# A change to a kernel

A Trainium2 kernel in Tile. Each change is traced through the code before it is run; then its result is given, and at the end why.

## The inputs

From the reference program:

~~~python
kernel_name = 'mk_seq_preln_d2_jaxref_r4_9938b0'
~~~

The reference program's inputs, by name, type and shape:

~~~text
L0_attn_x: float32 [4, 1024, 256]
L0_attn_W_qkv: float32 [256, 768]
L0_attn_W_out: float32 [256, 256]
L0_ffn_gate_w: float32 [256, 8]
L0_ffn_gate_b: float32 [8]
L0_ffn_rw1: float32 [8, 256, 512]
L0_ffn_rb1: float32 [8, 512]
L0_ffn_rw2: float32 [8, 256, 512]
L0_ffn_rb2: float32 [8, 512]
L0_ffn_rw3: float32 [8, 512, 256]
L0_ffn_rb3: float32 [8, 256]
L0_ffn_sw1: float32 [2, 256, 512]
L0_ffn_sb1: float32 [2, 512]
L0_ffn_sw2: float32 [2, 256, 512]
L0_ffn_sb2: float32 [2, 512]
L0_ffn_sw3: float32 [2, 512, 256]
L0_ffn_sb3: float32 [2, 256]
L1_attn_wq: float32 [256, 256]
L1_attn_bq: float32 [256]
L1_attn_wk: float32 [256, 256]
L1_attn_bk: float32 [256]
L1_attn_wv: float32 [256, 256]
L1_attn_bv: float32 [256]
L1_attn_wo: float32 [256, 256]
L1_attn_bo: float32 [256]
L1_attn_gamma: float32 [256]
L1_attn_beta: float32 [256]
L1_ffn_gate_w: float32 [256, 8]
L1_ffn_experts: float32 [8, 256, 256]
~~~

## The kernel

This version passes the check below. Parts that the changes do not touch are left out, as marked.

~~~python
from contextlib import ExitStack
import concourse.bass as bass
import concourse.tile as tile
from concourse import mybir
from concourse._compat import with_exitstack
from concourse.masks import make_identity
F32 = mybir.dt.float32
F32R = mybir.dt.float32r
BF16 = mybir.dt.bfloat16
I32 = mybir.dt.int32
U32 = mybir.dt.uint32
AF = mybir.ActivationFunctionType
ALU = mybir.AluOpType
AX = mybir.AxisListType
PSUM = bass.MemoryType.PSUM
P = 128
D = 256
NB = 4
S = 1024
NT = NB * S // P
UT = 4
UN = UT * P
NU = NT // UT
H = 16
DH = 16
WIN = 64
E = 8
FF = 512
NF = FF // P
CAP = S // E
RB_LOG = 8
RB = 1 << RB_LOG
RBLOCKS = 2 * NT * P // RB + E - 1
EPS = 1e-5
CLIP = 1e-6
NEG = -1e30
# ... lines 37 to 70 left out
):
    nc = tc.nc
    mm = nc.tensor.matmul
    const = ctx.enter_context(tc.tile_pool(name="const", bufs=1))
    small = ctx.enter_context(tc.tile_pool(name="small", bufs=3))
    env = {}
    def open_psum(stack, **tags):
        env["ps"] = {
            tag: (stack.enter_context(tc.tile_pool(name=f"ps_{tag}", bufs=bufs, space=PSUM, reuse_waits="tile")), banks)
            for tag, (banks, bufs) in tags.items()
        }
    def psum(tag):
        pool, banks = env["ps"][tag]
        return pool.tile([P, 512 * banks], F32, tag=tag, name=f"ps_{tag}")
    def two_banks():
        return psum("two")
    def y_bank():
        return psum("y")
    def one_bank():
        return psum("one")
    x_rows = x_in.rearrange("b s d -> (b s) d")
    out_rows = out.rearrange("b s d -> (b s) d")
    x_t = []
    for i in range(NT):
        xt = const.tile([P, D], F32, tag=f"x{i}", name=f"x{i}")
        nc.sync.dma_start(out=xt, in_=x_rows[i * P : (i + 1) * P, :])
        x_t.append(xt)
    ident = const.tile([P, P], F32, tag="ident", name="ident")
    make_identity(nc, ident)
    identb = const.tile([P, P], BF16, tag="identb", name="identb")
    make_identity(nc, identb)
    eps_t = const.tile([P, 1], F32, tag="eps", name="eps_t")
    nc.vector.memset(eps_t, EPS)
    Q_PARTS = (0, 0, 0, 1, 1, 2)
    K_PARTS = (0, 1, 2, 0, 1, 0)
    def inverse_root(dst, var):
        n = var.shape[1]
        def tiny(name, dtype=F32):
            return small.tile([P, n], dtype, tag=f"{name}{n}", name=name)
# ... lines 110 to 118 left out
    def statistics(tiles):
        n = len(tiles)
        mv = small.tile([P, n, 2], F32, tag="mvn", name="mvn")
        for j, t in enumerate(tiles):
            st = small.tile([P, 6], F32, tag="st", name="st")
            nc.vector.bn_stats(st, t)
            nc.vector.bn_aggr(mv[:, j, :], st)
        rstd = small.tile([P, n], F32, tag="rstdn", name="rstdn")
        inverse_root(rstd, mv[:, :, 1])
        return mv, rstd
    def transposed(tiles):
        tp = one_bank()
        for jj in range(2):
            for kc in range(2):
                nc.tensor.transpose(
                    tp[:, kc * D + jj * P : kc * D + (jj + 1) * P],
                    tiles[jj][:, kc * P : (kc + 1) * P],
                    ident,
                )
        return tp.rearrange("p (k t) -> p k t", k=2)
    def split_transposed(tiles, pool, bufs=None):
        n = len(tiles) * P
        xh = pool.tile([P, 2, n], F32R, tag="xh", name="xh", bufs=bufs)
        xl = pool.tile([P, 2, n], F32R, tag="xl", name="xl", bufs=bufs)
        for j2 in range(len(tiles) // 2):
            split_pair(xh, xl, j2, tiles)
        return xh, xl
    def split_pair(xh, xl, j2, tiles):
        src = transposed(tiles[2 * j2 : 2 * j2 + 2])
        hi = xh[:, :, j2 * D : (j2 + 1) * D]
        nc.scalar.copy(hi, src)
        nc.vector.tensor_tensor(xl[:, :, j2 * D : (j2 + 1) * D], src, hi.bitcast(F32), ALU.subtract)
    def mm3(dst, lhs, rhs, lcols, rcols, first=True, last=True):
        n = 0
        for kc in range(2):
            for a, b in ((0, 0), (0, 1), (1, 0)):
                mm(
                    dst,
                    lhsT=lhs[a][:, kc, lcols],
                    rhs=rhs[b][:, kc, rcols],
                    start=(first and n == 0),
                    stop=(last and n == 5),
                )
                n += 1
    def three_parts(dst, src, bias=None):
        left = env["p"].tile([P, 512], F32, tag="left3", name="left3", bufs=2)
        if bias is None:
            nc.scalar.copy(dst[:, 0], src)
            nc.vector.tensor_tensor(left, src, dst[:, 0], ALU.subtract)
        else:
            nc.scalar.activation(dst[:, 0], src, AF.Identity, bias=bias)
            nc.vector.scalar_tensor_tensor(left, src, bias, dst[:, 0], ALU.add, ALU.subtract)
        nc.scalar.copy(dst[:, 1], left)
        nc.gpsimd.tensor_tensor(dst[:, 2], left, dst[:, 1], ALU.subtract)
    def bf16_parts(dst, src):
        left = small.tile([P, src.shape[1]], F32, tag="left", name="left")[: src.shape[0]]
        nc.vector.tensor_copy(dst[:, 0], src)
        nc.vector.tensor_tensor(left, src, dst[:, 0], ALU.subtract)
        nc.vector.tensor_copy(dst[:, 1], left)
        nc.vector.tensor_tensor(dst[:, 2], left, dst[:, 1], ALU.subtract)
    def head_rows(pool, w, name):
        t = pool.tile([P, 2, D], F32, name=name)
        for r in range(4):
            nc.scalar.dma_start(
                out=t[32 * r : 32 * r + 32],
                in_=w.rearrange("(r g x) e -> r x g e", r=4, g=2)[r],
            )
        return t
    def scale_shift(dst, lo, hi):
        n = hi - lo
        mv = small.tile([P, n, 2], F32, tag=f"mv{n}", name="mv")
        for j in range(n):
            st = small.tile([P, 6], F32, tag="st", name="st")
            nc.vector.bn_stats(st, x_t[lo + j])
            nc.vector.bn_aggr(mv[:, j, :], st)
        inverse_root(dst[:, 0, lo:hi], mv[:, :, 1])
        nc.vector.scalar_tensor_tensor(
            dst[:, 1, lo:hi], mv[:, :, 0], -1.0, dst[:, 0, lo:hi], ALU.mult, ALU.mult
        )
    def normal(dst, i, st):
        nc.scalar.activation(
            dst, x_t[i], AF.Identity, bias=st[:, 1, i : i + 1], scale=st[:, 0, i : i + 1]
        )
    def normalised_context(oT):
        q = env["p"].tile([P, 2, 2, 2, 2, 32], F32, tag="oq", name="oq", bufs=2)
        nc.vector.transpose(q.rearrange("p a g s b c -> p (a g s b c)"), oT)
        rec = small.tile([P, 16, 1], F32, tag="recn", name="recn")
        flat = q.rearrange("p a g s b c -> p (a g s b) c")
        nc.vector.reciprocal(rec, flat[:, :, DH : DH + 1])
        o = env["p"].tile([P, 2, 2, 2, 2, DH], F32, tag="on", name="on", bufs=2)
# ... lines 209 to 216 left out
        cT = env["p"].tile([P, 2, P], F32, tag="cTn", name="cTn", bufs=2)
# ... lines 218 to 221 left out
    dram0 = ctx.enter_context(tc.tile_pool(name="d0", bufs=1, space=bass.MemoryType.DRAM))
    x_rout = dram0.tile([RBLOCKS * RB, D], F32, name="x_rout")
    y_rout = dram0.tile([RBLOCKS * RB, D], F32, name="y_rout")
    pick_row = const.tile([P, 2, NT], I32, tag="pick_row", name="pick_row")
    pick_gate = const.tile([P, 2, NT], F32, tag="pick_gate", name="pick_gate")
    stat_f = const.tile([P, 2, NT], F32, tag="stat_f", name="stat_f")
    lg = const.tile([P, NT, E], F32, tag="lg", name="lg")
    with ExitStack() as lc:
        wpool = lc.enter_context(tc.tile_pool(name="a0_w", bufs=1))
        pool = env["p"] = lc.enter_context(tc.tile_pool(name="a0", bufs=2))
        dram = lc.enter_context(tc.tile_pool(name="a0_d", bufs=2, space=bass.MemoryType.DRAM))
        open_psum(lc, two=(2, 2), one=(1, 4))
        VT = 2
        VN = VT * P
        NV = NT // VT
        w_hi = wpool.tile([P, 2, 3 * D], F32R, name="w_hi")
        w_lo = wpool.tile([P, 2, 3 * D], F32R, name="w_lo")
        for m in range(3):
            cols = slice(m * D, (m + 1) * D)
            raw = pool.tile([P, 2, D], F32, tag="xh", name="raw")
# ... lines 242 to 247 left out
        wo_t = head_rows(wpool, w_out, "wo0")
        gw = wpool.tile([P, 2, E], F32, name="gw")
        nc.scalar.dma_start(out=gw, in_=gate0_w.rearrange("(k p) e -> p k e", p=P))
        gb = wpool.tile([P, 1, E], F32, name="gb")
        nc.gpsimd.dma_start(out=gb[:, 0], in_=gate0_b.partition_broadcast(P))
        mask_q, mask_k = [], []
        for first in range(2):
            mq = wpool.tile([P, 2, 192], BF16, name=f"mask_q{first}")
# ... lines 256 to 264 left out
            mk = wpool.tile([P, 8, WIN], BF16, name=f"mask_k{first}")
# ... lines 266 to 280 left out
        for n in range(4):
            q_st.append(wpool.tile([P, H, VN], BF16, name=f"q0_st{n}"))
            kt = wpool.tile([P, H, WIN + VN], BF16, name=f"k0_st{n}")
            nc.gpsimd.memset(kt[96:], -1.0)
            k_st.append(kt)
            vt = wpool.tile([P, 2 * VT, H, 32], F32, name=f"v0_st{n}")
            nc.gpsimd.memset(vt.rearrange("p w h c -> p (w h) c")[:, :, DH:], 1.0)
            v_st.append(vt)
        zeros = wpool.tile([P, 1, D], F32, name="zeros")
        nc.gpsimd.memset(zeros, 0.0)
        ZB = RBLOCKS * RB // P // 6
        stat0 = wpool.tile([P, 2, NT], F32, name="stat0")
        def clear_rows(n: int):
            nc.sync.dma_start(
                out=x_rout[n * ZB * P : (n + 1) * ZB * P].rearrange("(j p) d -> p j d", p=P),
                in_=zeros.to_broadcast([P, ZB, D]),
            )
        def begins(u: int) -> bool:
            return u % (S // VN) == 0
        def prepare(u: int):
# ... lines 301 to 312 left out
            for j in range(VT):
                xn = pool.tile([P, D], F32, tag="xnu", name="xnu", bufs=2 * VT)
# ... lines 315 to 320 left out
            for m in range(2):
# ... lines 322 to 327 left out
                parts = pool.tile([P, 3, 2, VN], BF16, tag="parts", name="parts")
# ... lines 329 to 340 left out
            for m, parts_of in enumerate((Q_PARTS, K_PARTS)):
                scratch = dram.tile([3, D, VN], BF16, tag=f"qk{m}", name=f"qk{m}")
# ... lines 343 to 359 left out
        def maxima(u: int, j: int, n: int):
            q, k = q_st[u % 4], k_st[u % 4]
            if n == 0:
                tops[u, j] = small.tile([P, H], F32, tag="tops", name="tops")
# ... lines 364 to 386 left out
        def top_rows(u: int, j: int):
            q = q_st[u % 4]
            mp = small.tile([P, 3, H], BF16, tag="mp", name="mp")
            bf16_parts(mp, tops.pop((u, j)))
            yield
            ps = env["ps"]["one"][0].tile([3 * H, P], BF16, tag="one", name="mT_ps")
            nc.tensor.transpose(ps, mp.rearrange("p i h -> p (i h)"), identb)
            mT = small.tile([3 * H, P], BF16, tag="mT", name="mT")
            nc.scalar.copy(mT, ps)
            yield
            scratch = dram.tile([3, H, P], BF16, tag="m_d", name="m_d", bufs=4)
            nc.gpsimd.dma_start(out=scratch.rearrange("i h t -> (i h) t"), in_=mT)
            nc.gpsimd.dma_start(out=q[96:99, :, j * P : (j + 1) * P], in_=scratch)
        held = {}
        def weights(u: int, j: int, w: int):
# ... lines 402 to 418 left out
            pt = pool.tile([P, H, WIN], F32, tag="pT", name="pT", bufs=3)
            nc.scalar.activation(pt.rearrange("p h q -> p (h q)"), sc, AF.Exp)
            return pt
        def sums(u: int, j: int, pts):
            oT = one_bank()
            for w in range(2):
                for g in range(4):
                    for r in range(4):
                        mm(
                            oT[32 * r : 32 * r + 32, w * D + g * WIN : w * D + (g + 1) * WIN],
                            lhsT=v_st[u % 4][:, 2 * j + w, 4 * r + g],
                            rhs=pts[w][:, 4 * r + g],
                            start=True,
                            stop=True,
                        )
            yield
            cT = normalised_context(oT)
            yield
            y_ps = one_bank()
            for gp in range(2):
                mm(y_ps[:, :D], lhsT=cT[:, gp], rhs=wo_t[:, gp], start=(gp == 0), stop=(gp == 1))
            yield
            xt = x_t[u * VT + j]
            nc.vector.tensor_tensor(xt, xt, y_ps[:, :D], ALU.add)
            if j == VT - 1:
                streams.append(gate(u))
        def gate(u: int):
# ... lines 446 to 449 left out
            for j in range(VT):
                xn = pool.tile([P, D], F32, tag="xnu", name="xnu", bufs=2 * VT)
# ... lines 452 to 454 left out
            xT = pool.tile([P, 2, VN], F32, tag="left3", name="xT")
# ... lines 456 to 474 left out
        streams = []
        def step():
            for s in list(streams):
                if next(s, streams) is streams:
                    streams.remove(s)
# ... lines 480 to 497 left out
    with ExitStack() as lc:
        wpool = lc.enter_context(tc.tile_pool(name="f0_w", bufs=1))
        epool = lc.enter_context(tc.tile_pool(name="f0_e", bufs=2))
        pool = lc.enter_context(tc.tile_pool(name="f0", bufs=2))
        NE = E + 2
        open_psum(lc, two=(2, 2), one=(1, 2), y=(1, 2))
        def split(raw, hi, lo, engines=("vector", "vector"), scale=None):
            if scale is not None:
                nc.scalar.mul(raw, raw, scale)
            if engines[0] == "gpsimd":
                nc.gpsimd.tensor_scalar(hi, raw, 1.0, 0.0, ALU.mult, ALU.add)
            elif engines[0] == "scalar":
                nc.scalar.copy(hi, raw)
            else:
                nc.vector.tensor_copy(hi, raw)
            getattr(nc, engines[1]).tensor_tensor(lo, raw, hi.bitcast(F32), ALU.subtract)
        def load_expert(w1, w2, w3, engines, scale=None):
            parts = []
            for n, w in enumerate((w1, w2, w3)):
                shape = [P, 2, FF] if n < 2 else [P, NF, D]
                raw = epool.tile(shape, F32, tag=f"raw{n}", name="raw", bufs=1)
                nc.sync.dma_start(out=raw, in_=w)
                hi = epool.tile(shape, F32R, tag=f"hi{n}", name="hi")
                lo = epool.tile(shape, F32R, tag=f"lo{n}", name="lo")
                split(raw, hi, lo, engines[n], scale if n == 2 else None)
                parts.append((hi, lo))
            return parts
# ... lines 525 to 536 left out
        gp = gc.enter_context(tc.tile_pool(name="f0_g", bufs=1))
        b3_raw = gp.tile([3 * NE, D], F32, name="b3_raw")
# ... lines 539 to 541 left out
        b3 = wpool.tile([3 * NE, D], F32R, name="b3")
        b3_lo = gp.tile([3 * NE, D], F32, name="b3_lo")
# ... lines 544 to 547 left out
        bT = wpool.tile([P, NE, 2, NF], F32, name="bT")
        for n, (rb, sb) in enumerate(((rb1, sb1), (rb2, sb2))):
            b_raw = gp.tile([NE, FF], F32, tag="b_raw", name="b_raw")
# ... lines 551 to 561 left out
        bT_d = dram0.tile([E, P, 2 * NF], F32, name="bT_d")
# ... lines 563 to 566 left out
        def t3(name, dtype=F32):
            return gp.tile([P, NT, E], dtype, name=name)
        def t2(name):
            return gp.tile([P, NT, 1], F32, name=name)
        def wide(a):
            return a.to_broadcast([P, NT, E])
        down_i = wpool.tile([P, E], I32, name="down_i")
        nc.gpsimd.iota(down_i, pattern=[[-1, E]], base=E, channel_multiplier=0)
        down = wpool.tile([P, 1, E], F32, name="down")
        v.tensor_copy(down[:, 0, :], down_i)
        before = wpool.tile([P, P], BF16, name="before")
# ... lines 578 to 582 left out
        ones_b = wpool.tile([P, P], BF16, name="ones_b")
        nc.gpsimd.memset(ones_b, 1.0)
        block_i = wpool.tile([P, RBLOCKS], I32, name="block_i")
        nc.gpsimd.iota(block_i, pattern=[[1, RBLOCKS]], base=0, channel_multiplier=0)
        block = wpool.tile([P, RBLOCKS, 1], F32, name="block")
# ... lines 588 to 618 left out
        ps = one_bank()
# ... lines 620 to 628 left out
        step = 1
# ... lines 630 to 635 left out
        blocks_i = gp.tile([P, 1, E], I32, name="blocks_i")
        cnt = gp.tile([P, 1, E], F32, name="cnt")
# ... lines 638 to 640 left out
        ends = [gp.tile([P, 1, E], F32, name=f"ends{n}") for n in range(2)]
        v.tensor_copy(ends[0], blocks_i)
        first = gp.tile([P, 1, E], F32, name="first")
        v.tensor_scalar(first, ends[0], -1.0, None, ALU.mult)
        a, b = ends
        step = 1
# ... lines 647 to 652 left out
        first_row = gp.tile([P, 1, E], F32, name="first_row")
        v.tensor_scalar(first_row, first, float(RB), None, ALU.mult)
        v.tensor_tensor(row, row, first_row.to_broadcast([P, NT, E]), ALU.add)
        rows_f = gp.tile([P, 2, NT], F32, name="rows_f")
# ... lines 657 to 662 left out
        cmp = gp.tile([P, RBLOCKS, E], F32, name="cmp")
# ... lines 664 to 669 left out
        of_f = gp.tile([P, RBLOCKS], F32, name="of_f")
        v.tensor_reduce(of_f, cmp, AX.X, ALU.add)
        v.tensor_scalar(of_f, of_f, -1.0, None, ALU.add)
        block_of = wpool.tile([P, RBLOCKS], I32, name="block_of")
        v.tensor_copy(block_of, of_f)
        share = gp.tile([P, NT, NE], F32, name="share")
        nc.gpsimd.memset(share, 0.5)
        v.tensor_tensor(share[:, :, :E], both, pr, ALU.mult)
        sh = wpool.tile([P, NT, 3 * NE], F32R, name="sh")
# ... lines 679 to 682 left out
        spool = lc.enter_context(tc.tile_pool(name="f0_s", bufs=2))
        def hidden(w, x, bias, f, n, hi_engine):
            ps = two_banks()
            for m in range(2):
                mm3(ps[:, m * n : (m + 1) * n], w[m], x, slice(f * P, (f + 1) * P), slice(0, n))
            act = spool.tile([P, n], F32, tag="act", name="act")
            nc.scalar.activation(act, ps[:, :n], AF.Silu, bias=bias[:, 0, f : f + 1])
            glu = spool.tile([P, n], F32, tag="glu", name="glu")
            v.scalar_tensor_tensor(glu, ps[:, n : 2 * n], bias[:, 1, f : f + 1], act, ALU.add, ALU.mult)
            gh = spool.tile([P, n], F32R, tag=f"gh{n}", name="gh", bufs=3 * UN // n)
            gl = spool.tile([P, n], F32R, tag=f"gl{n}", name="gl", bufs=3 * UN // n)
            split(glu, gh, gl, (hi_engine, "vector"))
            return gh, gl
        no_rows = wpool.tile([1, 512], BF16, name="no_rows")
        nc.gpsimd.memset(no_rows, 0.0)
        def half(banks, j):
            return banks[j // 2][:, (j % 2) * D : (j % 2 + 1) * D]
        def outward(dst, g, w3, f, j, first, last):
            for t, (a, b) in enumerate(((0, 0), (0, 1), (1, 0))):
                mm(
                    dst,
                    lhsT=g[a][:, j * P : (j + 1) * P],
                    rhs=w3[b][:, f],
                    start=(first and t == 0),
                    stop=(last and t == 2),
                    skip_group_check=True,
                )
        chunks = [(e, f) for e in range(2) for f in range(NF)]
        for u in range(NU):
            tiles = []
            for j in range(UT):
                i = u * UT + j
                xn = spool.tile([P, D], F32, tag="xn", name="xn", bufs=2 * UT)
# ... lines 716 to 726 left out
            for n in chunks + [None]:
                g = None
                if n is not None:
                    e, f = n
                    g = (e, f, hidden(shared[e], x2, bT[:, E + e], f, UN, "scalar"))
                if waiting is not None:
                    if ys is None:
                        ys = [y_bank() for _ in range(2)]
# ... lines 735 to 745 left out
            shT = spool.tile([3 * NE, UN], F32R, tag="shT", name="shT")
# ... lines 747 to 759 left out
        def ready(j: int):
            e = nc.sync.value_load(block_of[0:1, j : j + 1], min_val=0, max_val=E - 1)
            one = bass.ds(e, 1)
            xr = pool.tile([P, RB // P, D], F32, tag="xr", name="xr")
# ... lines 764 to 766 left out
            bias = pool.tile([P, 2, NF], F32, tag="bias", name="bias")
# ... lines 768 to 778 left out
        def finish(j: int, w, gs):
            ps = y_bank()
            for k in range(RB // P):
                for f in range(NF):
                    outward(half([ps], k), gs[f], w[2], f, k, f == 0, f == NF - 1)
            y = spool.tile([P, RB // P, D], F32, tag="glu", name="y")
            nc.scalar.copy(y.rearrange("p k d -> p (k d)"), ps)
            nc.sync.dma_start(
                out=y_rout[j * RB : (j + 1) * RB].rearrange("(k p) d -> p k d", p=P), in_=y
            )
        now, waiting = ready(0), None
        for j in range(RBLOCKS):
            w, x2, bias = now
            gs = []
            for f in range(NF):
                gs.append(hidden(w, x2, bias, f, RB, "scalar"))
                if f == 0 and waiting is not None:
                    finish(*waiting)
                if f == 0 and j + 1 < RBLOCKS:
# ... lines 798 to 800 left out
    def gathered(i: int):
        ygs = []
        for k in range(2):
            yg = env["p"].tile([P, D], F32, tag="xnu", name="yg", bufs=UT)
            nc.gpsimd.indirect_dma_start(
                out=yg[:, :],
                out_offset=None,
                in_=y_rout[:, :],
                in_offset=bass.IndirectOffsetOnAxis(ap=pick_row[:, k, i : i + 1], axis=0),
            )
            ygs.append(yg)
        return ygs
    def combine(i: int, ygs):
        for k in range(2):
            nc.vector.scalar_tensor_tensor(
                x_t[i], ygs[k], pick_gate[:, k, i : i + 1], x_t[i], ALU.mult, ALU.add
            )
    f1 = ctx.enter_context(tc.tile_pool(name="f1", bufs=1))
    f1_d = ctx.enter_context(tc.tile_pool(name="f1_d", bufs=1, space=bass.MemoryType.DRAM))
    BE = NB * E
    TB = S // P
    xn_d = [f1_d.tile([S, D], F32, name=f"xn_d{b}") for b in range(NB)]
    y_d = [f1_d.tile([E * CAP, D], F32, name=f"y_d{b}") for b in range(NB)]
    gw1 = f1.tile([P, 2, E], F32, name="gw1")
    nc.sync.dma_start(out=gw1, in_=gate1_w.rearrange("(k p) e -> p k e", p=P))
    ones = f1.tile([P, P], F32, name="ones")
    nc.gpsimd.memset(ones, 1.0)
    stat3, gates = stat_f, lg
    slot_gate = f1.tile([P, BE], F32, name="slot_gate")
    slot_tok = f1.tile([P, BE], F32, name="slot_tok")
    slot_row = f1.tile([P, BE], I32, name="slot_row")
    streams = []
    def step():
        env["step"] += 1
        for s in list(streams):
            if next(s, streams) is streams:
                streams.remove(s)
    def steps(n: int):
        for _ in range(n):
            yield
    def turn(n=3, rank=1):
        env["tickets"] += 1
        ticket = (rank, env["tickets"])
        env["queue"].append(ticket)
        while env["step"] < env["free"] or min(env["queue"]) != ticket:
            yield
        env["queue"].remove(ticket)
        env["free"] = env["step"] + n
    def gates_of(u: int):
        i = u * UT
        yield from steps(env["lag"] // 2)
        scale_shift(stat3, i, i + UT)
        yield from steps(env["lag"])
        for j2 in range(UT // 2):
            tiles = []
            for j in (2 * j2, 2 * j2 + 1):
                xn = env["p"].tile([P, D], F32, tag="y", name="xn3", bufs=UT + 1)
                normal(xn, i + j, stat3)
                t = (i + j) % TB
                nc.sync.dma_start(out=xn_d[(i + j) // TB][t * P : (t + 1) * P], in_=xn)
                tiles.append(xn)
            yield
            yield from turn(2, 2)
            xT = env["p"].tile([P, 2, D], F32, tag="left3", name="xT3")
            nc.scalar.copy(xT, transposed(tiles))
            yield
            yield from turn(2, 2)
            ps = one_bank()
            for jj in range(2):
                for kc in range(2):
                    mm(
                        ps[:, jj * E : (jj + 1) * E],
                        lhsT=xT[:, kc, jj * P : (jj + 1) * P],
                        rhs=gw1[:, kc],
                        start=(kc == 0),
                        stop=(kc == 1),
                    )
            yield
            nc.vector.tensor_scalar(
                gates[:, i + 2 * j2 : i + 2 * j2 + 2],
                ps[:, : 2 * E].rearrange("p (j e) -> p j e", j=2),
                CLIP,
                None,
                ALU.max,
            )
        env["gated"] = u
    def choose(b0: int, b1: int):
        nb = b1 - b0
        n = nb * E
        g = gates[:, b0 * TB : b1 * TB]
        by_seq = g.rearrange("p (b t) e -> p b t e", b=nb)
        for _ in range(8):
            part = small.tile([P, nb, E], F32, tag=f"part{nb}", name="part")
            nc.vector.tensor_reduce(part, by_seq.rearrange("p b t e -> p b e t"), AX.X, ALU.add)
            yield
            yield from turn(2, 2)
            ps = one_bank()
            mm(ps[:, :n], lhsT=ones, rhs=part.rearrange("p b e -> p (b e)"), start=True, stop=True)
            yield
            rc = small.tile([P, nb, 1, E], F32, tag=f"rc{nb}", name="rc")
            nc.vector.reciprocal(rc[:, :, 0], ps[:, :n].rearrange("p (b e) -> p b e", b=nb))
            nc.vector.tensor_tensor(by_seq, by_seq, rc.to_broadcast([P, nb, TB, E]), ALU.mult)
            rsum = small.tile([P, nb * TB, 1], F32, tag=f"rsum{nb}", name="rsum")
# ... lines 904 to 909 left out
        by_tile = env["p"].tile([P, TB, n], F32, tag="left3", name="by_tile")
# ... lines 911 to 914 left out
        w = env["p"].tile([P, E, 2, D], F32, tag="raw1", name="w_e", bufs=1)
        nc.sync.dma_start(out=w, in_=experts.rearrange("e (k p) f -> p e k f", p=P))
        space = env["p"].tile([n, 3, S], F32, tag="raw0", name="space", bufs=1)
        cur, nxt, tops = space[:, 0], space[:, 1], space[:, 2].rearrange("n (k m) -> n k m", m=CAP)
        for hf in range(2):
            yield from turn(2, 2)
            ps = one_bank()
            for t in range(4):
                nc.tensor.transpose(ps[:n, t * P : (t + 1) * P], by_tile[:, 4 * hf + t, :], ident)
# ... lines 924 to 940 left out
        yield from turn(2, 2)
        ps = one_bank()
        nc.tensor.transpose(ps[:, :n], top_v, ident[:n, :n])
        nc.tensor.transpose(ps[:, n : 2 * n], top_f, ident[:n, :n])
        yield
        slots = slice(b0 * E, b1 * E)
# ... lines 947 to 950 left out
        for e in range(E):
            for b in range(b0, b1):
                while env["open"] >= env["most_open"]:
                    yield
                env["open"] += 1
                streams.append(expert(b, e, w[:, e]))
                yield
    def expert(b: int, e: int, w):
        n = b * E + e
        xg = env["p"].tile([P, D], F32, tag="xnu", name="xg", bufs=UT)
        nc.gpsimd.indirect_dma_start(
            out=xg[:, :],
            out_offset=None,
            in_=xn_d[b][:, :],
            in_offset=bass.IndirectOffsetOnAxis(ap=slot_row[:, n : n + 1], axis=0),
        )
        yield
        yield
        yield from turn(2, 2)
        ps = one_bank()
        for kc in range(2):
            nc.tensor.transpose(ps[:, kc * P : (kc + 1) * P], xg[:, kc * P : (kc + 1) * P], ident)
        xgT = env["p"].tile([P, 2, P], F32, tag=("xh", "xl")[env["turned"] % 2], name="xgT", bufs=env["vx"])
        env["turned"] += 1
        nc.scalar.copy(xgT.rearrange("p k t -> p (k t)"), ps[:, :D])
        yield
        yield from turn(2, 2)
        ps = one_bank()
        for kc in range(2):
            mm(ps[:, :D], lhsT=xgT[:, kc], rhs=w[:, kc], start=(kc == 0), stop=(kc == 1))
        yield
        yg = env["p"].tile([P, D], F32, tag="vx", name="yg", bufs=env["vx"])
        nc.scalar.activation(yg, ps[:, :D], AF.Copy, scale=slot_gate[:, n : n + 1])
        nc.sync.dma_start(out=y_d[b][e * CAP : (e + 1) * CAP, :], in_=yg)
        env["open"] -= 1
    with ExitStack() as lc:
        wpool = lc.enter_context(tc.tile_pool(name="a1_w", bufs=1))
        pool = env["p"] = lc.enter_context(tc.tile_pool(name="a1", bufs=2))
        dram = lc.enter_context(tc.tile_pool(name="a1_d", bufs=2, space=bass.MemoryType.DRAM))
        HN = S // H
        open_psum(lc, two=(2, 2), w=(1, 2), one=(1, 1), o=(1, 1))
        UH = UN // HN
        GH = 4
        NG = NT * P // HN // GH
        wqkv = []
        for n, (w, f) in enumerate(((wq, DH**-0.5), (wk, None), (wv, None))):
            raw = pool.tile([P, 2, D], F32, tag=("xh", "xl")[n % 2], name="raw", bufs=1)
            nc.sync.dma_start(out=raw, in_=w.rearrange("(k p) e -> p k e", p=P))
            hi = wpool.tile([P, 2, D], F32R, name=f"w1_hi{n}")
            lo = wpool.tile([P, 2, D], F32R, name=f"w1_lo{n}")
# ... lines 1001 to 1005 left out
        wo_t = head_rows(wpool, wo, "wo1")
        b_cols = []
        for n, b in enumerate((bq, bk)):
            t = wpool.tile([P, 2], F32, name=f"b1_{n}")
# ... lines 1010 to 1013 left out
        rows_b = []
        for n, a in enumerate((gamma, beta, bo)):
            t = wpool.tile([P, D], F32, name=f"rows_b{n}")
# ... lines 1017 to 1019 left out
        bv_f = wpool.tile([3, D], F32, name="bv_f")
        nc.gpsimd.dma_start(out=bv_f, in_=bv.partition_broadcast(3))
        bv_p = wpool.tile([3, 3, D], BF16, name="bv_p")
        bf16_parts(bv_p, bv_f)
        bv3 = wpool.tile([3, D], BF16, name="bv3")
        for i in range(3):
            nc.sync.dma_start(out=bv3[i : i + 1], in_=bv_p[i : i + 1, i])
        ones3 = wpool.tile([3, P], BF16, name="ones3")
        nc.gpsimd.memset(ones3, 1.0)
        q_st, k_st, v_st = [], [], []
        for n in range(3):
            q_st.append(wpool.tile([P, GH, H, HN], BF16, name=f"q_st{n}"))
            kt = wpool.tile([P, GH, H, HN], BF16, name=f"k_st{n}")
            nc.gpsimd.memset(kt[96:], -1.0)
            k_st.append(kt)
            vt = wpool.tile([P, 2, GH // 2, 8, 32], F32, name=f"v_st{n}")
            nc.gpsimd.memset(vt.rearrange("p a j k c -> p (a j k) c")[:, :, DH:], 1.0)
            v_st.append(vt)
        stat1 = wpool.tile([P, 2, NT], F32, name="stat1")
        def fetch(u: int):
            for i in range(u * UT, (u + 1) * UT):
                ygs = gathered(i)
                yield from steps(5)
                combine(i, ygs)
                yield
        def prepare(u: int):
# ... lines 1046 to 1049 left out
            for j in range(UT):
                xn = pool.tile([P, D], F32, tag="xnu", name="xnu", bufs=UT)
# ... lines 1052 to 1056 left out
            xh = pool.tile([P, 2, UN], F32R, tag="xh", name="xh", bufs=1)
            xl = pool.tile([P, 2, UN], F32R, tag="xl", name="xl", bufs=1)
# ... lines 1059 to 1062 left out
            for n, parts_of in enumerate((Q_PARTS, K_PARTS)):
                scratch = dram.tile([3, D, UN], BF16, tag=f"qk{n}", name=f"qk{n}")
                parts = pool.tile([P, 3, 2, UN], BF16, tag="parts", name="parts", bufs=1)
# ... lines 1066 to 1078 left out
                raw = pool.tile([96, H, UN], BF16, tag=f"raw{n}", name=f"raw{n}", bufs=1)
# ... lines 1080 to 1085 left out
            for g in (2 * u, 2 * u + 1):
# ... lines 1087 to 1089 left out
                vx = pool.tile([P, 2, 8, DH], F32, tag="vx", name="vx", bufs=1)
# ... lines 1091 to 1124 left out
        def maxima(g: int, hh: int, qt: int):
            q, k_ = q_st[g % 3][:, hh], k_st[g % 3][:, hh]
            if (hh % 2, qt) == (0, 0):
                tops[g] = small.tile([P, 2, 8], F32, tag="tops", name="tops")
# ... lines 1129 to 1140 left out
        def top_rows(g: int, hh: int, top):
            mp = small.tile([P, 3, 16], BF16, tag="mp", name="mp")
# ... lines 1143 to 1145 left out
            ps = env["ps"]["one"][0].tile([48, P], BF16, tag="one", name="mT_ps")
            nc.tensor.transpose(ps, mp.rearrange("p i n -> p (i n)"), identb)
            yield
            mT = small.tile([48, P], BF16, tag="mT", name="mT")
            nc.scalar.copy(mT, ps)
            yield
            scratch = dram.tile([3, 2, H, HN], BF16, tag="m_d", name="m_d", bufs=4)
# ... lines 1153 to 1157 left out
        def weights(g: int, hh: int, k: int):
            q, k_ = q_st[g % 3][:, hh], k_st[g % 3][:, hh]
            pt = pool.tile([P, 1024], F32, tag="pT", name="pT", bufs=4)
# ... lines 1161 to 1171 left out
        held = {}
        def sums(g: int, hh: int, k: int, pt):
            if (hh % 2, k) == (0, 0):
                held["oT"] = psum("o")
            for r in range(4):
                mm(
                    held["oT"][32 * r : 32 * r + 32, (hh % 2) * D : (hh % 2 + 1) * D],
                    lhsT=v_st[g % 3][:, hh % 2, hh // 2, k],
                    rhs=pt[:, r * D : (r + 1) * D],
                    start=(k == 0),
                    stop=(k == 7),
                )
            if (hh % 2, k) == (1, 7):
                streams.append(output(g * GH // 2 + hh // 2, held.pop("oT")))
        def output(i: int, oT):
            oT_s = pool.tile([P, 512], F32, tag="left3", name="oT_s")
            nc.scalar.copy(oT_s, oT)
            yield
            y = pool.tile([P, D], F32, tag="y", name="y", bufs=UT + 1)
# ... lines 1191 to 1218 left out
            env["lag"] = 12 if i < NT - 1 else 1
            streams.append(gates_of(i // UT))
        env.update(step=0, free=0, tickets=0, valued=0, copied=0, turned=0, queue=[], open=0, most_open=2, gated=-1, roomy=False, vx=1)
        waiting, chosen = [], []
        UB = NU // NB
        LEAD = 44
# ... lines 1225 to 1228 left out
        for g in range(-2, NG):
            for n in range(GH * 8):
# ... lines 1231 to 1237 left out
                if g >= 0:
                    waiting.append((g, n // 8, n % 8, weights(g, n // 8, n % 8)))
                    if len(waiting) > (3 if waiting[0][1] % 2 == 0 and waiting[0][2] < 1 else 2):
                        sums(*waiting.pop(0))
                    if len(waiting) > 2 and waiting[0][2] > 0:
                        sums(*waiting.pop(0))
                if env["gated"] == NU - UB - 1 and not chosen:
                    chosen.append(choose(0, NB - 1))
                    streams.append(chosen[0])
        for w in waiting:
            sums(*w)
        while env["gated"] < NU - 1 or len(streams) > 0:
            step()
    with ExitStack() as lc:
        wpool = lc.enter_context(tc.tile_pool(name="f1_w", bufs=1))
        pool = env["p"] = lc.enter_context(tc.tile_pool(name="f1_p", bufs=2))
        open_psum(lc, two=(2, 2), one=(1, 4))
        env.update(vx=4, most_open=4)
        place_i = wpool.tile([P, S], I32, name="place_i")
        nc.gpsimd.iota(place_i, pattern=[[1, S]], base=0, channel_multiplier=0)
        place = wpool.tile([P, S], F32, name="place")
        nc.vector.tensor_copy(place, place_i)
        slot_i = wpool.tile([P, BE], I32, name="slot_i")
        nc.gpsimd.iota(slot_i, pattern=[[0, BE]], base=1, channel_multiplier=1)
        slot_col = wpool.tile([P, BE, BE], BF16, name="slot_col")
# ... lines 1263 to 1266 left out
        number_i = wpool.tile([P, E], I32, name="number_i")
        nc.gpsimd.iota(number_i, pattern=[[1, E]], base=0, channel_multiplier=0)
        number = wpool.tile([P, 1, E], F32, name="number")
        nc.vector.tensor_copy(number[:, 0, :], number_i)
        first_slot = wpool.tile([P, 1, E], F32, name="first_slot")
        nc.vector.tensor_scalar(first_slot, number, float(CAP), -1.0, ALU.mult, ALU.add)
        def collect(b0: int, b1: int):
            nb = b1 - b0
            n0, nn = b0 * E, nb * E
            rank_ps = two_banks()
            for n in range(nn):
                hot = pool.tile([P, S], BF16, tag="hot", name="hot", bufs=3)
# ... lines 1279 to 1288 left out
            rankT = wpool.tile([nn, S], F32, name=f"rankT{b0}")
# ... lines 1290 to 1296 left out
            TBB = TB * nb
            def t3(name):
                return wpool.tile([P, TBB, E], F32, name=f"{name}{b0}")
# ... lines 1300 to 1305 left out
            best = wpool.tile([P, TBB, 1], F32, name=f"best{b0}")
# ... lines 1307 to 1310 left out
            taken = wpool.tile([P, TBB], F32, name=f"taken{b0}")
            nc.vector.tensor_scalar(taken, best[:, :, 0], E - 0.5, None, ALU.is_gt)
            src_f = wpool.tile([P, TBB], F32, name=f"src_f{b0}")
            nc.vector.tensor_reduce(src_f, key, AX.X, ALU.add)
            nc.vector.tensor_tensor(src_f, src_f, taken, ALU.mult)
            src_row = wpool.tile([P, TBB], I32, name=f"src_row{b0}")
            nc.vector.tensor_copy(src_row, src_f)
            yield
            for b in range(b0, b1):
                for t in range(TB):
                    i, n = b * TB + t, t * nb + b - b0
                    yr = pool.tile([P, D], F32, tag="yr", name="yr", bufs=6)
# ... lines 1323 to 1333 left out
        last = choose(NB - 1, NB)
        rest = collect(0, NB - 1)
        streams.append(last)
        streams.append(rest)
        while streams:
            step()
        for _ in collect(NB - 1, NB):
            pass
_INS = [
# ... lines 1343 to 1350 left out
_OUTS = [((NB, S, D), "float32")]
def kernel(**inputs):
# ... lines 1353 to 1359 left out
    for name in _INS:
        a = _np.ascontiguousarray(inputs[name])
        arrays[f"in_{name}_dram"] = a
        args.append(nc.dram_tensor(f"in_{name}_dram", a.shape, _mybir.dt.from_np(a.dtype), kind="ExternalInput").ap())
    for i, (shape, dtype) in enumerate(_OUTS):
        dt = _mybir.dt.from_np(_np.dtype(dtype))
        args.append(nc.dram_tensor(f"out_{i}_dram", shape, dt, kind="ExternalOutput").ap())
# ... lines 1367 to 1372 left out
~~~

## The check

Each version is built for the chip and then run in the instruction-level simulator with its race detector on. The run must end, and the outputs must be finite and agree with the reference within bounds. A version can fail by a data race, a semaphore race, a deadlock, NaN or inf, wrong values, a read of memory that it has not written, or a refusal by the build. The simulator fills memory that was never written with NaN and refuses most reads of bytes that still belong to an earlier tile. Tile gives a tile its slot at its first write; tiles of one tag take their slots in the order in which the code first writes them, while other ready work may be reordered; a deadlock over slots is found when the kernel is built.

## Change 1, to the kernel above

~~~diff
--- before.py
+++ after.py
@@ -829,9 +829,11 @@
     slot_gate = f1.tile([P, BE], F32, name="slot_gate")
     slot_tok = f1.tile([P, BE], F32, name="slot_tok")
     slot_row = f1.tile([P, BE], I32, name="slot_row")
+    pool = env["p"] = ctx.enter_context(tc.tile_pool(name="a1", bufs=2))
     streams = []
     def step():
         env["step"] += 1
+        env["held"] = [t for t in env["held"] if t > env["step"]]
         for s in list(streams):
             if next(s, streams) is streams:
                 streams.remove(s)
@@ -842,10 +844,10 @@
         env["tickets"] += 1
         ticket = (rank, env["tickets"])
         env["queue"].append(ticket)
-        while env["step"] < env["free"] or min(env["queue"]) != ticket:
+        while len(env["held"]) >= env["banks"] or min(env["queue"]) != ticket:
             yield
         env["queue"].remove(ticket)
-        env["free"] = env["step"] + n
+        env["held"].append(env["step"] + n)
     def gates_of(u: int):
         i = u * UT
         yield from steps(env["lag"] // 2)
@@ -884,7 +886,7 @@
                 ALU.max,
             )
         env["gated"] = u
-    def choose(b0: int, b1: int):
+    def choose(b0: int, b1: int, rank: int):
         nb = b1 - b0
         n = nb * E
         g = gates[:, b0 * TB : b1 * TB]
@@ -893,7 +895,7 @@
             part = small.tile([P, nb, E], F32, tag=f"part{nb}", name="part")
             nc.vector.tensor_reduce(part, by_seq.rearrange("p b t e -> p b e t"), AX.X, ALU.add)
             yield
-            yield from turn(2, 2)
+            yield from turn(2, rank)
             ps = one_bank()
             mm(ps[:, :n], lhsT=ones, rhs=part.rearrange("p b e -> p (b e)"), start=True, stop=True)
             yield
@@ -912,12 +914,10 @@
             by_tile.rearrange("p t (b e) -> p t b e", b=nb), by_seq.rearrange("p b t e -> p t b e")
         )
         yield
-        w = env["p"].tile([P, E, 2, D], F32, tag="raw1", name="w_e", bufs=1)
-        nc.sync.dma_start(out=w, in_=experts.rearrange("e (k p) f -> p e k f", p=P))
-        space = env["p"].tile([n, 3, S], F32, tag="raw0", name="space", bufs=1)
+        space = env["p"].tile([n, 3, S], F32, tag=f"raw{env['chosen']}", name="space", bufs=1)
         cur, nxt, tops = space[:, 0], space[:, 1], space[:, 2].rearrange("n (k m) -> n k m", m=CAP)
         for hf in range(2):
-            yield from turn(2, 2)
+            yield from turn(2, rank)
             ps = one_bank()
             for t in range(4):
                 nc.tensor.transpose(ps[:n, t * P : (t + 1) * P], by_tile[:, 4 * hf + t, :], ident)
@@ -938,7 +938,7 @@
                 yield
         nc.vector.tensor_copy(top_f, top_i)
         yield
-        yield from turn(2, 2)
+        yield from turn(2, rank)
         ps = one_bank()
         nc.tensor.transpose(ps[:, :n], top_v, ident[:n, :n])
         nc.tensor.transpose(ps[:, n : 2 * n], top_f, ident[:n, :n])
@@ -948,44 +948,9 @@
         nc.vector.tensor_copy(slot_tok[:, slots], ps[:, n : 2 * n])
         nc.vector.tensor_copy(slot_row[:, slots], slot_tok[:, slots])
         yield
-        for e in range(E):
-            for b in range(b0, b1):
-                while env["open"] >= env["most_open"]:
-                    yield
-                env["open"] += 1
-                streams.append(expert(b, e, w[:, e]))
-                yield
-    def expert(b: int, e: int, w):
-        n = b * E + e
-        xg = env["p"].tile([P, D], F32, tag="xnu", name="xg", bufs=UT)
-        nc.gpsimd.indirect_dma_start(
-            out=xg[:, :],
-            out_offset=None,
-            in_=xn_d[b][:, :],
-            in_offset=bass.IndirectOffsetOnAxis(ap=slot_row[:, n : n + 1], axis=0),
-        )
-        yield
-        yield
-        yield from turn(2, 2)
-        ps = one_bank()
-        for kc in range(2):
-            nc.tensor.transpose(ps[:, kc * P : (kc + 1) * P], xg[:, kc * P : (kc + 1) * P], ident)
-        xgT = env["p"].tile([P, 2, P], F32, tag=("xh", "xl")[env["turned"] % 2], name="xgT", bufs=env["vx"])
-        env["turned"] += 1
-        nc.scalar.copy(xgT.rearrange("p k t -> p (k t)"), ps[:, :D])
-        yield
-        yield from turn(2, 2)
-        ps = one_bank()
-        for kc in range(2):
-            mm(ps[:, :D], lhsT=xgT[:, kc], rhs=w[:, kc], start=(kc == 0), stop=(kc == 1))
-        yield
-        yg = env["p"].tile([P, D], F32, tag="vx", name="yg", bufs=env["vx"])
-        nc.scalar.activation(yg, ps[:, :D], AF.Copy, scale=slot_gate[:, n : n + 1])
-        nc.sync.dma_start(out=y_d[b][e * CAP : (e + 1) * CAP, :], in_=yg)
-        env["open"] -= 1
+        env["chosen"] += 1
     with ExitStack() as lc:
         wpool = lc.enter_context(tc.tile_pool(name="a1_w", bufs=1))
-        pool = env["p"] = lc.enter_context(tc.tile_pool(name="a1", bufs=2))
         dram = lc.enter_context(tc.tile_pool(name="a1_d", bufs=2, space=bass.MemoryType.DRAM))
         HN = S // H
         open_psum(lc, two=(2, 2), w=(1, 2), one=(1, 1), o=(1, 1))
@@ -1003,7 +968,7 @@
             nc.vector.tensor_copy(hi, raw)
             nc.vector.tensor_tensor(lo, raw, hi.bitcast(F32), ALU.subtract)
             wqkv.append((hi, lo))
-        wo_t = head_rows(wpool, wo, "wo1")
+        wo_t = head_rows(f1, wo, "wo1")
         b_cols = []
         for n, b in enumerate((bq, bk)):
             t = wpool.tile([P, 2], F32, name=f"b1_{n}")
@@ -1013,7 +978,7 @@
         nc.vector.tensor_scalar(b_cols[0], b_cols[0], DH**-0.5, None, ALU.mult)
         rows_b = []
         for n, a in enumerate((gamma, beta, bo)):
-            t = wpool.tile([P, D], F32, name=f"rows_b{n}")
+            t = f1.tile([P, D], F32, name=f"rows_b{n}")
             nc.gpsimd.dma_start(out=t, in_=a.partition_broadcast(P))
             rows_b.append(t)
         gamma_b, beta_b, bo_b = rows_b
@@ -1035,7 +1000,7 @@
             vt = wpool.tile([P, 2, GH // 2, 8, 32], F32, name=f"v_st{n}")
             nc.gpsimd.memset(vt.rearrange("p a j k c -> p (a j k) c")[:, :, DH:], 1.0)
             v_st.append(vt)
-        stat1 = wpool.tile([P, 2, NT], F32, name="stat1")
+        stat1 = f1.tile([P, 2, NT], F32, name="stat1")
         def fetch(u: int):
             for i in range(u * UT, (u + 1) * UT):
                 ygs = gathered(i)
@@ -1218,7 +1183,7 @@
                 yield
             env["lag"] = 12 if i < NT - 1 else 1
             streams.append(gates_of(i // UT))
-        env.update(step=0, free=0, tickets=0, valued=0, copied=0, turned=0, queue=[], open=0, most_open=2, gated=-1, roomy=False, vx=1)
+        env.update(step=0, banks=1, held=[], tickets=0, valued=0, copied=0, queue=[], chosen=0, gated=-1, roomy=False)
         waiting, chosen = [], []
         UB = NU // NB
         LEAD = 44
@@ -1242,17 +1207,20 @@
                     if len(waiting) > 2 and waiting[0][2] > 0:
                         sums(*waiting.pop(0))
                 if env["gated"] == NU - UB - 1 and not chosen:
-                    chosen.append(choose(0, NB - 1))
+                    chosen.append(choose(0, NB - 1, 2))
                     streams.append(chosen[0])
         for w in waiting:
             sums(*w)
-        while env["gated"] < NU - 1 or len(streams) > 0:
+        env["banks"] = 0
+        for _ in range(3):
             step()
     with ExitStack() as lc:
         wpool = lc.enter_context(tc.tile_pool(name="f1_w", bufs=1))
-        pool = env["p"] = lc.enter_context(tc.tile_pool(name="f1_p", bufs=2))
+        tpool = lc.enter_context(tc.tile_pool(name="f1_p", bufs=2))
         open_psum(lc, two=(2, 2), one=(1, 4))
-        env.update(vx=4, most_open=4)
+        env.update(banks=4, done=[0] * NB)
+        w_e = wpool.tile([P, E, 2, D], F32, name="w_e")
+        nc.sync.dma_start(out=w_e, in_=experts.rearrange("e (k p) f -> p e k f", p=P))
         place_i = wpool.tile([P, S], I32, name="place_i")
         nc.gpsimd.iota(place_i, pattern=[[1, S]], base=0, channel_multiplier=0)
         place = wpool.tile([P, S], F32, name="place")
@@ -1270,12 +1238,38 @@
         nc.vector.tensor_copy(number[:, 0, :], number_i)
         first_slot = wpool.tile([P, 1, E], F32, name="first_slot")
         nc.vector.tensor_scalar(first_slot, number, float(CAP), -1.0, ALU.mult, ALU.add)
+        def expert(b: int, e: int, late: int):
+            n = b * E + e
+            xg = tpool.tile([P, D], F32, tag="xg", name="xg", bufs=4)
+            nc.gpsimd.indirect_dma_start(
+                out=xg[:, :],
+                out_offset=None,
+                in_=xn_d[b][:, :],
+                in_offset=bass.IndirectOffsetOnAxis(ap=slot_row[:, n : n + 1], axis=0),
+            )
+            yield
+            yield from turn(2, 1 - late)
+            ps = one_bank()
+            for kc in range(2):
+                nc.tensor.transpose(ps[:, kc * P : (kc + 1) * P], xg[:, kc * P : (kc + 1) * P], ident)
+            xgT = tpool.tile([P, 2, P], F32, tag="xgT", name="xgT", bufs=4)
+            nc.scalar.copy(xgT.rearrange("p k t -> p (k t)"), ps[:, :D])
+            yield
+            yield from turn(2, 1 - late)
+            ps = one_bank()
+            for kc in range(2):
+                mm(ps[:, :D], lhsT=xgT[:, kc], rhs=w_e[:, e, kc], start=(kc == 0), stop=(kc == 1))
+            yield
+            yg = tpool.tile([P, D], F32, tag="yg", name="yg", bufs=4)
+            nc.scalar.activation(yg, ps[:, :D], AF.Copy, scale=slot_gate[:, n : n + 1])
+            nc.sync.dma_start(out=y_d[b][e * CAP : (e + 1) * CAP, :], in_=yg)
+            env["done"][b] += 1
         def collect(b0: int, b1: int):
             nb = b1 - b0
             n0, nn = b0 * E, nb * E
             rank_ps = two_banks()
             for n in range(nn):
-                hot = pool.tile([P, S], BF16, tag="hot", name="hot", bufs=3)
+                hot = tpool.tile([P, S], BF16, tag="hot", name="hot", bufs=3)
                 nc.vector.tensor_scalar(hot, place, slot_tok[:, n0 + n : n0 + n + 1], None, ALU.is_equal)
                 for hf in range(2):
                     mm(
@@ -1317,9 +1311,11 @@
             nc.vector.tensor_copy(src_row, src_f)
             yield
             for b in range(b0, b1):
+                while env["done"][b] < E:
+                    yield
                 for t in range(TB):
                     i, n = b * TB + t, t * nb + b - b0
-                    yr = pool.tile([P, D], F32, tag="yr", name="yr", bufs=6)
+                    yr = tpool.tile([P, D], F32, tag="yr", name="yr", bufs=6)
                     nc.gpsimd.indirect_dma_start(
                         out=yr[:, :],
                         out_offset=None,
@@ -1331,14 +1327,21 @@
                     )
                     nc.sync.dma_start(out=out_rows[i * P : (i + 1) * P, :], in_=yr)
                     yield
-        last = choose(NB - 1, NB)
-        rest = collect(0, NB - 1)
-        streams.append(last)
-        streams.append(rest)
-        while streams:
+        collected, last = 0, None
+        while True:
+            if last is None and env["gated"] == NU - 1:
+                last = choose(NB - 1, NB, 0)
+                streams.append(last)
+            if collected < env["chosen"]:
+                b0, b1 = ((0, NB - 1), (NB - 1, NB))[collected]
+                for e in range(E):
+                    for b in range(b0, b1):
+                        streams.append(expert(b, e, collected))
+                streams.append(collect(b0, b1))
+                collected += 1
+            if not streams:
+                break
             step()
-        for _ in collect(NB - 1, NB):
-            pass
 _INS = [
     "L0_attn_x", "L0_attn_W_qkv", "L0_attn_W_out",
     "L0_ffn_gate_w", "L0_ffn_gate_b",
~~~

### Trace

1. The diff, in order.
 - Pool `a1` opens on `ctx` before the streams; the `a1` block no longer opens it.
 - `step`/`turn`: one time `free` becomes a list `held`, limited by `env["banks"]`.
 - `choose`: takes a rank, drops the `w_e` load (tag `raw1`), uses tag `raw{chosen}` for `space`, no longer starts experts, and counts `chosen`.
 - Old `expert` is removed, and with it the `open`/`most_open` limit.
 - `wo_t`, `rows_b`, `stat1` move from `a1_w` to `f1`.
 - `env.update` swaps its keys; the drain loop becomes `banks = 0` and three steps.
 - Last block: `tpool` (`f1_p`), `w_e` in `f1_w`, new `expert` with tags `xg`, `xgT`, `yg` of 4 slots; `collect` waits on `done[b]`.
 - A driver loop appends choose, experts and collect.

2. SBUF space. Does keeping `a1` open overflow the last block? The first block keeps const + small + f1 + a1 + a1_w, and the five moved tiles only change pool. The last block replaces a1_w by f1_w + f1_p. What stays in a1_w: w1 6×2048 = 12288, q_st 3×8192, k_st 3×8192, v_st 3×4096, bv/ones3 about 3300; about 77000 bytes. f1_w: w_e 16384, place_i and place 8192, slot_col 2048, rankT 2×4096, small ones under 1 KiB, and `t3` tiles at 768+256 bytes a pair. f1_p: xg, xgT, yg 4 KiB each, hot 6 KiB, yr 6 KiB = 24576. The printed sum is near 60000 without `t3`, so six `t3` pairs still leave about 10 KB below a1_w. The last block is the smaller one.

3. Names. After the `a1` block, a live `output` or `gates_of` reads `pool`, `env["p"]`, `wo_t`, `gamma_b`, `stat1`, `gw1`. `pool` is not rebound, because the last block now binds `tpool`. `wpool` is rebound, but the moved tiles are read through their own names. `held`, `banks` and `chosen` are set in `env.update` before the first `step()`; `done` is set before any expert. These are bound in time.

4. PSUM tiles across the pool change. Can a stream still read a bank of the closed `one` pool? With `banks=0`, `len(held) >= 0` is always true, so nobody new takes a turn. A turn taken at step s expires at s+3 at the latest (`n=3`), and its readers come in s..s+2. Three steps cover them. The last `output` reads `oT` at its first `next`, by `nc.scalar.copy(oT_s, oT)`, within those steps. The middle of `output` is left out, so its turn length is taken from the default. On the printed lines this holds.

5. `space` tags. If `last` creates its `space` while choose 0 still runs, both use `raw0` with one slot, and the second waits for the first. Choose 0 started at `gated == 5` and does not read anything of `last`. Two `by_tile` fit the two `left3` slots. With only these two choose streams, `last` parks at most its two half banks before choose 0's final bank, and four exist. No cycle shows here.

6. `w_e` is written by a DMA into its own tile before any expert is written in the code; its readers are ordered by Tile. `done[b]` reaches E only after all eight `y_d[b]` stores were issued in the code, so the gathers in `collect` come later and Tile orders them on the DRAM tile. Closed.

7. Expert streams by hand. When `chosen` becomes 1, the driver runs `for e in range(E): for b in range(b0, b1): streams.append(expert(...))` with b in 0..2, so 24 streams are appended before the next `step()`. In that step, A, each runs to its first `yield`: 24 gathers into tag `xg`, 4 slots. An `xg` slot is freed by its transposes, which come in the same order.

8. Step A+1. Each stream enters `turn(2, 1)`. Call the tickets of rank 1 T1..T24, issued in stream order in this one pass. With `held` empty, experts 1 to 4 find `min(queue) == ticket` and fewer than 4 held; each writes its transposes into a `one` tile, then `copy(xgT...)` into xgT 1 to 4, and yields. Experts 5 to 24 stay queued with T5..T24. If other streams hold some banks, fewer pass at first, but the ticket order is the same.

9. Step A+2. Experts 1 to 4 ask for their second turn, for the matmul. Their tickets are T25..T28 with the same rank. `min(env["queue"])` is T5, and `held` is full until A+3. At A+3, experts 5 to 8 take the banks, not 1 to 4. At A+5 experts 9 to 12 do, and so on; at A+11 experts 21 to 24. Only after T24 has left the queue does expert 1 pass and write its matmul. So in the code, all 24 transposes and all 24 copies into `xgT` precede the first `mm(ps[:, :D], lhsT=xgT[:, kc], ...)`.

10. Do the slots allow that order? Tag `xgT` has `bufs=4`. xgT 1 to 4 are released only after the matmuls of experts 1 to 4. The copy to xgT 5 is that tile's first write, and needs one of those slots. The PSUM tiles of experts 5 to 8 are filled by their transposes but cannot be released, since their reader is the blocked copy. They occupy all four slots of `one`. The bank for the matmul of expert 1 is a later tile of the same tag `one`, written in the code after the banks of experts 9 to 24.

11. Could reordering escape? The matmul of expert 1 has its operands ready, but its output tile must get a `one` slot after experts 9 to 24 got theirs, since tiles of a tag are first written in code order. Expert 9's tile waits for the bank of one of experts 5 to 8. Chain: copy 5 waits for matmul 1; matmul 1 waits in the order of `one` behind transpose 9; transpose 9 waits for copy 5. This is closed.

12. Could something else break the chain? Two `late` values exist, but all 24 have `late = 0`. Streams of rank 0 (`last`) only add `one` tiles between; they free neither an `xgT` slot nor the banks of 5 to 8. `collect` waits on `done`, which only grows at trace time. The removed block had `while env["open"] >= env["most_open"]: yield`, which kept at most four experts open; nothing in the new driver takes that place.

13. Weighing. Space, names and the pool change close on the printed lines. The slot cycle between `xgT` (4 slots) and `one` (4 banks) follows from the ticket order on every schedule, with 24 experts queued at once. The generators themselves finish in Python, so the cycle would appear when Tile allots the slots during the build. The forecast is a deadlock.

Verdict before the run: it deadlocks (chance of passing: 5 in 100).

### Result

The version deadlocked.

~~~text
DeadlockException: Deadlock detected!
Tile xgT_27498 (needed by I-27499, InstTensorCopy from kernel.py::1256) is waiting for a slot of tag 'xgT' (without tag= or offset=, a tile's tag is its name) of pool 'f1_p' (bufs=4); all of that tag's slots are held by xgT_27466, xgT_27471, xgT_27476, xgT_27481.
Tile ps_one_27554 (needed by I-27555, InstMatmult from kernel.py::1254) is waiting for a slot of tag 'one' of pool 'ps_one' (bufs=4); all of that tag's slots are held by ps_one_27495, ps_one_27500, ps_one_27505, ps_one_27510.
Tile xg_27406 (needed by I-27409, InstDMACopy from kernel.py::1244) is waiting for a slot of tag 'xg' (without tag= or offset=, a tile's tag is its name) of pool 'f1_p' (bufs=4); all of that tag's slots are held by xg_27390, xg_27394, xg_27398, xg_27402.
If the tiles on a line above must be live at the same time, raise bufs= for their tag or give some of them another tag.
  line 1370, in kernel: with _tile.TileContext(nc, schedule_with_timeline_sim=True) as tc:
~~~

## Trying a fix

Step 11 found this cycle, with step 12's missing limit behind it: xgT_27498 is copy 5, ps_one_27554 is expert 9's transposes, and xg_27406 is a gather queued behind them. The repair caps admission before the gather.

~~~diff
--- before.py
+++ after.py
@@ -1219,5 +1219,5 @@
         tpool = lc.enter_context(tc.tile_pool(name="f1_p", bufs=2))
         open_psum(lc, two=(2, 2), one=(1, 4))
-        env.update(banks=4, done=[0] * NB)
+        env.update(banks=4, done=[0] * NB, open=0)
         w_e = wpool.tile([P, E, 2, D], F32, name="w_e")
         nc.sync.dma_start(out=w_e, in_=experts.rearrange("e (k p) f -> p e k f", p=P))
@@ -1241,4 +1241,7 @@
         def expert(b: int, e: int, late: int):
             n = b * E + e
+            while env["open"] >= 4:
+                yield
+            env["open"] += 1
             xg = tpool.tile([P, D], F32, tag="xg", name="xg", bufs=4)
             nc.gpsimd.indirect_dma_start(
@@ -1265,4 +1268,5 @@
             nc.sync.dma_start(out=y_d[b][e * CAP : (e + 1) * CAP, :], in_=yg)
             env["done"][b] += 1
+            env["open"] -= 1
         def collect(b0: int, b1: int):
             nb = b1 - b0
~~~

At most four experts lie between gather and store, so each new `xg`, `xgT` or `yg` tile finds a slot whose last use is earlier in the code. Admitted experts always finish, so `done` still reaches E. No memory is added. The remaining risk is a fault that the deadlock hid: a bank that `collect` takes without a turn in left-out lines, or streams that cross the pool change. A pass is likely. Chance of passing: 80 in 100.

The patched version passed the check.

The run confirms that the cap lets the build order its slots and that the check then passes; the version was not run on a chip. The patch cures the fault: while four experts are open, a further gather waits for one to close. It gives up part of the change: a late expert's rank 0 counts only after admission. The run shows that a cap is enough, not that the repair must be one.

## Why change 1 failed

The deciding rule is that tiles of one tag are first written in code order, as stated under "The check", and that a slot is free only after the last use of its tile. So a reader that frees a slot, and itself needs a tile of another tag, must be written before tiles that wait for that slot have filled the other tag. Before the change, `while env["open"] >= env["most_open"]` protected these lines: it stood in `choose`, ahead of each expert's gather.

On a chip. The build stops while the instructions are being ordered, so no program exists and nothing reaches a chip.

The trace in hindsight. Steps 8 to 11 decided it, and they hold: one rank, four `xgT` slots, four `one` banks. Step 12's remark that nothing takes the place of the old limit is borne out by the patched version, which restores one and passes.

Step 7 counts 24 gathers on four `xg` slots without naming them as a third wait; the message shows that wait as a consequence of the same block.

Steps 2, 4 and 5 rested partly on left-out lines (`choose`, `output`, `collect`). The pass of the patched version settles space, the closed `one` pool and the `space` tags for the check, since it keeps them all.

To carry over. When a change removes a limit on how many coroutine streams are open, write out the order in which the code then writes their stages. A tag may fill with first-stage tiles; check that the second stage that frees them does not need a slot of another tag that tiles waiting for it have already filled.
